# A change to a kernel

A Trainium2 kernel in raw Bass. Each change is traced through the code before it is run; then its result is given, and at the end why.

## The inputs

From the reference program:

~~~python
kernel_name = 'mk_adaln_attn_ffn_d1_seqx_r4_3b4c06'
~~~

The reference program's inputs, by name, type and shape:

~~~text
x: float32 [32, 64, 1024]
itok_B_0_2: int32 [32]
itok_B_0_7: int32 [32]
L0_cond_W: float32 [1024, 1024]
L0_cond_lora_A: float32 [5, 1024, 32]
L0_cond_lora_B_w: float32 [1024, 32]
L0_attn_w_qkv: float32 [1536, 1024]
L0_attn_b_qkv: float32 [1536]
L0_attn_w_o: float32 [1024, 1024]
L0_attn_b_o: float32 [1024]
L0_cond2_W: float32 [1024, 1024]
L0_cond2_Wr: float32 [8, 1024]
L0_cond2_A: float32 [8, 16, 1024]
L0_cond2_B: float32 [8, 1024, 16]
L0_ffn_W_base: float32 [1024, 1024]
L0_ffn_b_base: float32 [1024]
L0_ffn_W_router: float32 [8, 1024]
L0_ffn_A: float32 [8, 16, 1024]
L0_ffn_B: float32 [8, 1024, 16]
~~~

## The kernel

This version passes the check below. Parts that the changes do not touch are left out, as marked.

~~~python
import numpy as np
import concourse.bass as bass
from concourse import mybir
from collections import namedtuple
from contextlib import ExitStack
F32 = mybir.dt.float32
F32R = mybir.dt.float32r
BF16 = mybir.dt.bfloat16
I32 = mybir.dt.int32
ALU = mybir.AluOpType
ACT = mybir.ActivationFunctionType
AX = mybir.AxisListType
P = 128
BATCH, SEQ, D = 32, 64, 1024
TOK = BATCH * SEQ
UNITS = TOK // P
BPU = P // SEQ
KT = D // P
HEADS, KVH, HD = 32, 8, 32
GRP = HEADS // KVH
QUADS = KVH // 4
QKV = (HEADS + 2 * KVH) * HD
QK = (HEADS + KVH) * HD
BANK = 512
NCH = QKV // BANK
# ... lines 26 to 37 left out
def need(engine, semaphore, value):
    if isinstance(value, int) and value <= 0:
        return
    engine.wait_ge(semaphore, value)
Programs = namedtuple("Programs", "sync scalar gpsimd vector tensor")
def build(nc, a):
    with ExitStack() as ctx:
        names = {}
        def sem(name):
            if name not in names:
                names[name] = ctx.enter_context(nc.semaphore(name))
            return names[name]
        a = dict(a, attn=nc.dram_tensor("attn_scratch", (UNITS, P, KT * P), F32, kind="Internal").ap())
        psum = ctx.enter_context(nc.psum_tensor("psum", [P, 8, BANK], F32))
# ... lines 52 to 55 left out
        with ExitStack() as shared:
            _, x1, x1_out, a_raw, index = (shared.enter_context(nc.sbuf_tensor(n, shape, dt)) for n, shape, dt in (
                ("x_place", [P, 2, D], F32), ("x1", [P, D], F32), ("x1_out", [P, D], F32),
                ("a_raw", [P, BPU, KT, LR], F32), ("index", [1, BATCH], I32)))
# ... lines 60 to 93 left out
def halves(c, b):
    flat = c[:, b, :, :].rearrange("p k c -> p (k c)")
    return flat[:, 0:D], flat[:, D:2 * D]
def by_tile(flat):
    return flat.rearrange("p (k t) -> p k t", k=KT)
class Fold:
# ... lines 100 to 105 left out
        self.psum, self.ring, self.c, self.c_h, self.c_l, self.odd = psum, ring, c, c[:, 0, :, :, :], c[:, 1, :, :, :], odd
# ... lines 107 to 156 left out
    def high_half(self, act, ch, e, h):
        act.wait_ge(self.chunk_loaded[h], 16 * (ch + 1))
        act.activation(self.c_h[:, self.buffer(e), self.half(h), :], self.raw_chunk(h), ACT.Copy).then_inc(self.chunk_high, 1)
# ... lines 160 to 162 left out
    def high_w(self, act, k):
        act.wait_ge(self.w_loaded[k], 16)
        act.activation(self.w_h[:, k, :], self.w_raw[k], ACT.Copy).then_inc(self.w_high, 1)
    def high_lora(self, act):
        act.wait_ge(self.lb_loaded, 16)
        act.wait_ge(self.w_low, KT)
        for r in range(0, self.high_cols, self.lr):
            last = act.activation(self.lb_h[:, :, r:r + self.lr], self.lb_raw, ACT.Copy)
        last.then_inc(self.lb_high, 1)
    def high_out(self, act, i, j, e, width, src):
        dst = self.out_h(i, j, e, width) if i < KT else self.lora_h(j, e, width)
        act.activation(dst, src, ACT.Copy).then_inc(self.out_high, 1)
    def copy_side(self, act, ch, e, i, width):
# ... lines 176 to 178 left out
        act.activation(self.sums[:, i % self.GROUP, 0:width], self.tile_ps(e, i, 2 * width)[:, width:2 * width], ACT.Copy).then_inc(self.copied, 1)
# ... lines 180 to 205 left out
    def low_half(self, dve, ch, e, h):
        dve.wait_ge(self.chunk_high, 2 * ch + h + 1)
        high = self.c_h[:, self.buffer(e), self.half(h), :]
        dve.tensor_tensor(self.c_l[:, self.buffer(e), self.half(h), :], self.raw_chunk(h), high.bitcast(F32), ALU.subtract).then_inc(self.chunk_low, 1)
# ... lines 210 to 212 left out
    def low_lora(self, dve):
# ... lines 214 to 221 left out
        dve.tensor_tensor(low, self.lb_raw, high, ALU.subtract).then_inc(self.lb_low, 1)
    def low_out(self, dve, i, j, e, width, src):
        pairs = [(self.out_l(i, j, e, width), self.out_h(i, j, e, width), src)] if i < KT else self.lora_l(j, e, width, src)
        for lo, hi, part in pairs:
            last = dve.tensor_tensor(lo, part, hi.bitcast(F32), ALU.subtract)
# ... lines 227 to 245 left out
    def add_up(self, dve, e, i, width):
        dve.wait_ge(self.copied, i + 1)
        total = self.sums[:, i % self.GROUP, 0:width]
        dve.tensor_tensor(total, self.tile_ps(e, i, width), total, ALU.add).then_inc(self.summed, 1)
    def low_w(self, dve, k):
        dve.wait_ge(self.w_high, k + 1)
        dve.tensor_tensor(self.w_l[:, k, :], self.w_raw[k], self.w_h[:, k, :].bitcast(F32), ALU.subtract).then_inc(self.w_low, 1)
    def products(self, pe, out, i, k, e, width, start, only=None, beside=False):
# ... lines 254 to 298 left out
def fold_qkv(nc, a, sem, keep, psum, ring, c, lb_h):
    def sb(name, shape, dt=F32R, stack=keep):
        return stack.enter_context(nc.sbuf_tensor(name, shape, dt))
# ... lines 302 to 304 left out
    p1_h, p1_l = sb("p1_h", [P, chunks - 1, KT, FCH]), sb("p1_l", [P, chunks - 1, KT, FCH])
    end_h, end_l = sb("end_h", [P, KT, FCH + BPU * LR]), sb("end_l", [P, KT, FCH + BPU * LR])
    pb = sb("pb", [P, QKV])
    with ExitStack() as st:
        w_h, w_l = sb("w_h", [P, KT, D], stack=st), sb("w_l", [P, KT, D], stack=st)
        lb_l = sb("lb_l", [P, KT, P], stack=st)
# ... lines 311 to 326 left out
def folding_qkv(fold, sem, begin_next):
# ... lines 328 to 330 left out
    left, right = slice(0, BANK), slice(BANK, D)
# ... lines 332 to 345 left out
    def scalar(act):
        act.wait_ge(lead_in, 16)
        act.activation(high[:, 0:1, :], raw[:, 0:1, :], ACT.Copy).then_inc(lead_high, 1)
        act.wait_ge(w0_in, 16)
        act.activation(fold.w_h[:, 0, left], fold.w_raw[0][:, left], ACT.Copy).then_inc(w0_high, 1)
        act.wait_ge(fold.w_loaded[0], 16)
        act.activation(fold.w_h[:, 0, right], fold.w_raw[0][:, right], ACT.Copy).then_inc(fold.w_high, 1)
        act.wait_ge(fold.chunk_loaded[0], 16)
        act.activation(high[:, 1:HALF, :], raw[:, 1:HALF, :], ACT.Copy).then_inc(fold.chunk_high, 1)
# ... lines 355 to 364 left out
    def vector(dve):
        dve.wait_ge(lead_high, 1)
        dve.tensor_tensor(low[:, 0:1, :], raw[:, 0:1, :], high[:, 0:1, :].bitcast(F32), ALU.subtract).then_inc(lead_low, 1)
        fold.low_w(dve, 0)
        dve.wait_ge(fold.chunk_high, 1)
        dve.tensor_tensor(low[:, 1:HALF, :], raw[:, 1:HALF, :], high[:, 1:HALF, :].bitcast(F32), ALU.subtract).then_inc(fold.chunk_low, 1)
# ... lines 371 to 379 left out
        pe.wait_ge(lead_high, 1)
        pe.wait_ge(w0_high, 1)
        for n in range(3):
            if n == 1:
                pe.wait_ge(lead_low, 1)
            elif n == 2:
                pe.wait_ge(fold.w_low, 1)
            for i in range(KT):
                if n == 0 and i == KT // 2:
                    pe.wait_ge(fold.w_high, 1)
                fold.products(pe, fold.first_ps(i), i, 0, 0, FCH, i < fold.FIRST, n)
        pe.wait_ge(fold.chunk_low, 1)
    def tensor(pe):
        lead(pe)
        for k in range(1, KT):
            fold.first(pe, k)
        fold.first_lora(pe)
        fold.later(pe)
    return Programs(sync, scalar, gpsimd, vector, tensor)
def load_unit(sp, sem, a, ring, u, half):
    cols = slice(half * HALF * P, (half + 1) * HALF * P)
    sp.dma_start(ring[:, 3, cols], a["x_t"][bass.ds(u, 1), :, half * HALF:(half + 1) * HALF, :]
                 .rearrange("o p k t -> (o p) (k t)")).then_inc(sem(f"x_in{half}"), 16)
def attention(nc, a, sem, keep, psum, ring, c_h, c_l, a_raw, index, fold1, fold2):
    def sb(name, shape, dt=F32):
        return keep.enter_context(nc.sbuf_tensor(name, shape, dt))
    w_h, w_l, pb = fold1.weights_h, fold1.weights_l, fold1.pb
    x_raw = by_tile(ring[:, 3, :])
    x_h, x_l = (by_tile(part) for part in halves(c_h, 0))
    a_h, a_l = (w[1][:, :, FCH:FCH + BPU * LR] for w in (w_h, w_l))
    low4 = sb("low4", [P, 4, LR])
    lows = sb("lows", [P, P], F32R)
    qkv = sb("qkv", [P, QKV])
    b_bc = sb("b_bc", [P, QKV])
    NH = HEADS + KVH
    rot_t = sb("rot_t", [P, 2, NH, HD // 2])
    roped = sb("roped", [P, NH, HD // 2, 2])
    q_h, q_l = (sb(n, [P, BPU, QUADS * GRP, SEQ], F32R) for n in ("q_h", "q_l"))
    keys = sb("keys", [P, QUADS * P])
    k_h, k_l = (sb(n, [P, QUADS, BPU, 4, SEQ], F32R) for n in ("k_h", "k_l"))
    v_hl = sb("v_hl", [P, 2, QUADS, 2, 2, HD], F32R)
    vb_h, vb_l = (sb(n, [P, BPU, QUADS, 2, 4, HD], F32R) for n in ("vb_h", "vb_l"))
    prob = sb("prob", [P, BPU, 2, KVH, SEQ])
    smax, ssum, sinv = (sb(n, [P, BPU, 2, KVH]) for n in ("smax", "ssum", "sinv"))
    pt_h, pt_l = (sb(n, [P, QUADS, 2, 2, P], F32R) for n in ("pt_h", "pt_l"))
    attn = ring[:, 2, :].rearrange("p (k b t) -> p k b t", k=KT, b=BPU)
# ... lines 426 to 439 stand in the diff
    half_done = sem("half_done")
    low_copied, low_t, low_high, low_ready = sem("low_copied"), sem("low_t"), sem("low_high"), sem("low_ready")
    qkv_done, qkv_out = sem("qkv_done"), sem("qkv_out")
    bank_out, low_done = sem("bank_out"), sem("low_done")
    rot_re, rot_im, rotated = sem("rot_re"), sem("rot_im"), sem("rotated")
# ... lines 445 to 457 stand in the diff
        return t_ps[:, turn, at * P:(at + n) * P].rearrange("p (n b t) -> p n b t", n=n, b=BPU)
    def diag(vb, b, h):
        flat = vb[h * SEQ:(h + 1) * SEQ, b, :, :, :, :].rearrange("p q j c d -> p q (j c d)")
        return flat.rearrange("p q (m d) -> p q m d", d=HD)[:, :, h:h + 7:6, :]
    TURNS = [(0, ["k0", "k1", 0, 1]), (1, [2, 3, 4, 5]), (0, [6, 7])]
    def steps(engine, step):
        step(0, True, False, False, True)
        step(1, True, True, False, True)
        with engine.Fori(2, UNITS - 1) as u:
            step(u, True, True, True, True)
        step(UNITS - 1, True, True, True, False)
        step(UNITS, False, True, True, False)
        step(UNITS + 1, False, False, True, False)
    def ks(half):
        return slice(half * HALF, (half + 1) * HALF)
    def sync(sp):
        def load_x(u):
            for half in range(2):
                need(sp, x_low, 2 * u + half - 1)
                load_unit(sp, sem, a, ring, u, half)
        def load_a(u):
            need(sp, a_low, u)
            for b in range(BPU):
                lab = sp.value_load(index[0:1, bass.ds(u * BPU + b, 1)], min_val=0, max_val=LAB - 1)
                sp.dma_start(a_raw[:, b, :, :], a["lora_a"][bass.ds(lab, 1), :, :, :].rearrange("o p k r -> (o p) k r")).then_inc(a_in, 16)
        def step(u, main, score, value, nxt):
            w = u - 2
            if nxt:
                load_x(u + 1)
                load_a(u + 1)
            if score and not value:
                sp.wait_ge(fold2.chunk_low, 2)
                for k in range(fold2.early):
                    fold2.load_w(sp, k)
            if score and not main:
                sp.wait_ge(half_done, 2 * UNITS)
                for k in range(fold2.early, KT):
                    fold2.load_w(sp, k)
                sp.wait_ge(x_low, 2 * UNITS)
                fold2.load_lora(sp)
                sp.wait_ge(fold2.w_low, fold2.early)
                for h in range(2):
                    fold2.load_chunk(sp, 1, h)
            if value:
                sp.wait_ge(pv_out, 2 * w + 2)
                sp.dma_start(a["attn"][bass.ds(w, 1), :, :].rearrange("o p c -> (o p) c"),
# ... lines 504 to 508 left out
        sp.dma_start(index[:, :], a["labeler"]).then_inc(index_in, 16)
        sp.wait_ge(index_in, 16)
        load_a(0)
        sp.wait_ge(fold1.done, fold1.TILES * fold1.chunks)
        for dst, src in consts:
            sp.dma_start(dst, src).then_inc(const_in, 16)
# ... lines 515 to 518 left out
    def high_x(act, u, half):
        act.wait_ge(x_in[half], 16 * (u + 1))
        need(act, half_done, 2 * u + half - 1)
        act.activation(x_h[:, ks(half), :], x_raw[:, ks(half), :], ACT.Copy).then_inc(x_high, 1)
    def high_a(act, u):
        act.wait_ge(a_in, 32 * (u + 1))
        need(act, low_done, u)
        act.activation(a_h[:, :, :].rearrange("p k (b r) -> p b k r", b=BPU), a_raw[:, :, :, :], ACT.Copy).then_inc(a_high, 1)
# ... lines 527 to 530 left out
    def scalar(act):
        def queries(v, turn, at, n0, n1):
            return act.activation(q_h[:, :, n0:n1, :].rearrange("p b n t -> p n b t"), q_ps(turn, at, n1 - n0), ACT.Copy)
        def values_out(w, b):
            act.wait_ge(pv_done, 2 * w + b + 1)
            if b == 0:
                need(act, stored, 16 * w)
            act.activation(attn[:, :, b, :], s_ps[:, b, :].rearrange("p (k t) -> p k t", k=KT), ACT.Copy).then_inc(pv_out, 1)
        def probs_high(w, b):
            act.wait_ge(pt_done, 2 * w + b + 1)
            act.activation(pt_h[:, :, :, :, :].rearrange("p q j g t -> p q (j g t)"), t_ps[:, :, :], ACT.Copy).then_inc(pt_high, 1)
        def exp_scores(v, b, sums):
            act.wait_ge(s_sub, 2 * v + b + 1)
            if sums:
                for g in range(2):
                    for c in range(KVH):
                        last = act.activation(prob[:, 0, g, c, :], prob[:, 0, g, c, :], ACT.Exp, scale=SCALE, accum_out=ssum[:, 0, g, c:c + 1])
            else:
                last = act.activation(prob[:, b, :, :, :], prob[:, b, :, :, :], ACT.Exp, scale=SCALE)
            last.then_inc(s_exp, 1)
        def step(u, main, score, value, nxt):
# ... lines 552 to 554 left out
            if score:
                act.wait_ge(qkv_out, v + 1)
                act.activation(v_hl[:, 0, :, :, :, :].rearrange("p q j h d -> p (q j h d)"), qkv[:, QK:QKV], ACT.Copy).then_inc(v_high, 1)
# ... lines 558 to 567 left out
                        fold2.high_w(act, 3)
                    else:
                        fold2.high_chunk(act, 1, 1)
                values_out(w, 1)
            if score:
                act.wait_ge(qk_t, 3 * v + 1)
                need(act, k_low, v)
                act.activation(keys[:, :], t_ps[:, 0, 0:QUADS * P], ACT.Copy).then_inc(k_out, 1)
                queries(v, 0, 2, 0, 2).then_inc(qk_high, 1)
                act.wait_ge(qk_t, 3 * v + 2)
                queries(v, 1, 0, 2, 6).then_inc(qk_high, 1)
                act.wait_ge(k_out, v + 1)
                for c in range(4):
                    act.activation(k_h[:, :, :, c, :].rearrange("p q b t -> p (q b) t"), k_tiles(), ACT.Copy, scale=hmask[:, c:c + 1]).then_inc(k_high, 1)
                act.wait_ge(qk_t, 3 * v + 3)
                queries(v, 0, 0, 6, 8).then_inc(qk_high, 1)
                act.wait_ge(v_high, v + 1)
                act.wait_ge(vb_zero, 2)
                need(act, pv_done, 2 * v)
                for b in range(BPU):
                    for h in range(2):
                        last = act.activation(diag(vb_h, b, h), v_hl[b * SEQ:(b + 1) * SEQ, 0, :, :, h, :].bitcast(F32), ACT.Copy)
                last.then_inc(vb_high, 1)
                if not main:
                    fold2.high_w(act, 4)
            if nxt:
                high_x(act, u + 1, 0)
            if score:
                if not main:
                    fold2.high_w(act, 5)
                    fold2.high_w(act, 6)
                exp_scores(v, 0, main)
                if not main:
                    fold2.high_w(act, 7)
                exp_scores(v, 1, False)
            if main:
                act.wait_ge(low_done, u + 1)
                for b in range(BPU):
                    rows = slice(b * SEQ, (b + 1) * SEQ)
                    last = act.activation(low4[rows, :, :], down_ps[rows, b * LR:(b + 1) * LR].unsqueeze(1).to_broadcast([SEQ, 4, LR]), ACT.Copy, scale=LORA_SCALE)
                last.then_inc(low_copied, 1)
                act.wait_ge(low_t, u + 1)
                act.activation(lows[:, :], low_ps, ACT.Copy).then_inc(low_high, 1)
            if nxt:
                high_a(act, u + 1)
                high_x(act, u + 1, 1)
            elif main:
# ... lines 615 to 622 stand in the diff
        def split_x(u, half):
            pool.wait_ge(x_high, 2 * u + half + 1)
            pool.tensor_tensor(x_l[:, ks(half), :], x_raw[:, ks(half), :], x_h[:, ks(half), :].bitcast(F32), ALU.subtract).then_inc(x_low, 1)
        def split_a(u):
            pool.wait_ge(a_high, u + 1)
            pool.tensor_tensor(a_l[:, :, :].rearrange("p k (b r) -> p b k r", b=BPU), a_raw[:, :, :, :],
                               a_h[:, :, :].bitcast(F32).rearrange("p k (b r) -> p b k r", b=BPU), ALU.subtract).then_inc(a_low, 1)
        def normalise(v, b):
            pool.wait_ge(s_inv, 2 * v + b + 1)
            rows = prob[:, b, :, :, :].rearrange("p g c k -> p (g c) k")
            pool.tensor_tensor(rows, rows, sinv[:, b, :, :].rearrange("p g c -> p (g c)").unsqueeze(2).to_broadcast([P, 2 * KVH, SEQ]),
                               ALU.mult).then_inc(s_norm, 1)
        def step(u, main, score, value, nxt):
            v = u - 1
            if score:
                pool.wait_ge(rot_re, v + 1)
                pool.tensor_tensor(roped[:, :, :, 0], roped[:, :, :, 0], rot_t[:, 0, :, :], ALU.subtract).then_inc(rotated, 1)
                pool.wait_ge(rot_im, v + 1)
                pool.tensor_tensor(roped[:, :, :, 1], roped[:, :, :, 1], rot_t[:, 1, :, :], ALU.add).then_inc(rotated, 1)
            if nxt:
                split_x(u + 1, 0)
            if score:
                normalise(v, 0)
            if nxt:
                split_a(u + 1)
                split_x(u + 1, 1)
            if score:
                normalise(v, 1)
        split_x(0, 0)
        split_a(0)
        split_x(0, 1)
        pool.wait_ge(fold1.done, fold1.TILES * fold1.chunks)
        pool.memset(vb_h[:, :, :, :, :, :].bitcast(F32), 0.0).then_inc(vb_zero, 1)
        pool.memset(vb_l[:, :, :, :, :, :].bitcast(F32), 0.0).then_inc(vb_zero, 1)
        steps(pool, step)
    def vector(dve):
        def rotate(v, part):
            pairs = qkv[:, 0:QK].rearrange("p (h i two) -> p h i two", i=HD // 2, two=2)
            for n, (dst, table) in enumerate(((roped[:, :, :, part], (cos, sin)[part]), (rot_t[:, part, :, :], (sin, cos)[part]))):
                last = dve.tensor_tensor(dst, pairs[:, :, :, n], table[:, :].unsqueeze(1).to_broadcast([P, NH, HD // 2]), ALU.mult)
            last.then_inc((rot_re, rot_im)[part], 1)
        def probs_low(w, b):
            dve.wait_ge(pt_high, 2 * w + b + 1)
            dve.tensor_tensor(pt_l[:, :, :, :, :].rearrange("p q j g t -> p q (j g t)"), t_ps[:, :, :],
                              pt_h[:, :, :, :, :].bitcast(F32).rearrange("p q j g t -> p q (j g t)"), ALU.subtract).then_inc(pt_low, 1)
        def queries(v, turn, at, n0, n1):
            dve.tensor_tensor(q_l[:, :, n0:n1, :].rearrange("p b n t -> p n b t"), q_ps(turn, at, n1 - n0),
                              q_h[:, :, n0:n1, :].bitcast(F32).rearrange("p b n t -> p n b t"), ALU.subtract).then_inc(qk_low, 1)
        def flat(b):
            return prob[:, b, :, :, :].rearrange("p g c k -> p (g c) k")
        def row(t, b):
            return t[:, b, :, :].rearrange("p g c -> p (g c)")
        def inverse_sum(v, b, summed=False):
            dve.wait_ge(s_exp, 2 * v + b + 1)
            if not summed:
                dve.tensor_reduce(row(ssum, b), flat(b), AX.X, ALU.add).then_inc(s_sum, 1)
                dve.wait_ge(s_sum, UNITS + b if isinstance(v, int) and v == UNITS - 1 else v + 1)
            dve.reciprocal(row(sinv, b), row(ssum, b)).then_inc(s_inv, 1)
        def step(u, main, score, value, nxt):
            v, w = u - 1, u - 2
            if value:
                if score and not main:
                    fold2.low_w(dve, 0)
                probs_low(w, 0)
            if score:
                dve.wait_ge(qkv_out, v + 1)
                dve.wait_ge(const_in, 16 * len(consts))
                need(dve, rotated, 2 * v)
                need(dve, qk_t, 3 * v)
                rotate(v, 0)
                rotate(v, 1)
                dve.wait_ge(v_high, v + 1)
                dve.tensor_tensor(v_hl[:, 1, :, :, :, :].rearrange("p q j h d -> p (q j h d)"), qkv[:, QK:QKV],
                                  v_hl[:, 0, :, :, :, :].rearrange("p q j h d -> p (q j h d)").bitcast(F32), ALU.subtract).then_inc(v_low, 1)
            if value and not score:
                inverse_sum(w, 1)
                fold2.low_w(dve, 7)
                fold2.low_lora(dve)
            if score and not main:
                fold2.low_w(dve, 1)
            if value:
                probs_low(w, 1)
            if score and not main:
                fold2.low_w(dve, 2)
                fold2.low_w(dve, 3)
            if value and not score:
                fold2.low_chunk(dve, 1, 1)
            if score:
                dve.wait_ge(qk_high, 3 * v + 1)
                queries(v, 0, 2, 0, 2)
                dve.wait_ge(qk_high, 3 * v + 2)
                queries(v, 1, 0, 2, 6)
                for c in range(4):
                    dve.wait_ge(k_high, 4 * v + c + 1)
                    last = dve.scalar_tensor_tensor(k_l[:, :, :, c, :].rearrange("p q b t -> p (q b) t"), k_tiles(), hmask[:, c:c + 1],
                                                    k_h[:, :, :, c, :].bitcast(F32).rearrange("p q b t -> p (q b) t"), ALU.mult, ALU.subtract)
                last.then_inc(k_low, 1)
                dve.wait_ge(qk_high, 3 * v + 3)
                queries(v, 0, 0, 6, 8)
                dve.wait_ge(v_low, v + 1)
                dve.wait_ge(vb_zero, 2)
                need(dve, pv_done, 2 * v)
                for b in range(BPU):
                    for h in range(2):
                        last = dve.tensor_copy(diag(vb_l, b, h), v_hl[b * SEQ:(b + 1) * SEQ, 1, :, :, h, :].bitcast(F32))
# ... lines 728 to 748 stand in the diff
                dve.wait_ge(low_high, u + 1)
                rows = slice(2 * LR, 3 * LR)
                dve.tensor_tensor(lows[rows, :], low_ps[rows, :], lows[rows, :].bitcast(F32), ALU.subtract).then_inc(low_ready, 1)
                need(dve, v_high, u)
                need(dve, v_low, u)
                need(dve, rot_im, u)
                dve.wait_ge(const_in, 16 * len(consts))
                for n in range(NCH):
                    dve.wait_ge(qkv_done, NCH * u + n + 1)
                    to, bias = (t[:, n * BANK:(n + 1) * BANK].rearrange("p (o c) -> p o c", o=2) for t in (qkv, b_bc))
                    dve.tensor_tensor(to, out[n] if n < NCH - 1 else psum[:, 2:4, 0:FCH], bias, ALU.add).then_inc(bank_out if n < NCH - 1 else qkv_out, 1)
        fold2.low_chunk(dve, 0, 0)
        steps(dve, step)
    def tensor(pe):
        PASSES = ((x_h, w_h), (x_h, w_l), (x_l, w_h))
        def moving(w, n, k):
            chunks, end = w
            return chunks[:, 2 * n:2 * n + 2, k, :] if n < 2 else chunks[:, 4, k, :] if n == 2 else end[:, k, :]
        def parts(k):
            every = range(len(PASSES))
            if k == 0:
                return [[(n, p) for n in pieces for p in every] for pieces in ((0,), (1,), (2, 3))]
            if k < KT - 1:
                return [[(n, p) for n in range(4)] for p in every]
            rest = [[(n, p) for n in range(3)] for p in every]
            return [[(3, p) for p in every] + rest[0]] + rest[1:]
        def project(u, k, part):
            if k % HALF == 0 and part == 0:
                pe.wait_ge(x_low, 2 * u + k // HALF + 1)
            if k == 0 and part == 0:
                pe.wait_ge(a_low, u + 1)
            if isinstance(u, int) and u == 0 and part == 0:
                pe.wait_ge(fold1.out_low, (fold1.chunks - 1) * fold1.TILES + max(k + 1, 2 * fold1.GROUP))
            for n, p in parts(k)[part]:
                first = k == 0 and p == 0
                if first and n < NCH - 1:
                    need(pe, bank_out, (NCH - 1) * (u - 1) + n + 1)
                elif first:
                    need(pe, qkv_out, u)
                to = out[n] if n < 3 else psum[:, 3, 0:FCH + BPU * LR]
                sx, w = PASSES[p]
                mm = pe.matmul(to, sx[:, k, :], moving(w, n, k), start=first, stop=False, skip_group_check=True)
                if k == KT - 1 and n == 3 and p == len(PASSES) - 1:
                    mm.then_inc(low_done, 1)
            if k == KT - 1 and part == 0:
                transpose_down(u)
            if k % HALF == HALF - 1 and part == len(PASSES) - 1:
                mm.then_inc(half_done, 1)
        def transpose_qk(v, turns):
            if 0 in turns:
                pe.wait_ge(rotated, 2 * v + 2)
                need(pe, pt_low, 2 * v)
            flat = roped[:, :, :, :].rearrange("p h i two -> p (h i two)")
            for turn in turns:
                to, tiles = TURNS[turn]
                if turn == 2:
                    pe.wait_ge(qk_low, 3 * v + 1)
                for at, n in enumerate(tiles):
                    col = (QUADS * GRP + int(n[1]) if isinstance(n, str) else n) * P
                    mm = pe.transpose(t_ps[:, to, at * P:(at + 1) * P], flat[:, col:col + P], ident[:, :])
                mm.then_inc(qk_t, 1)
        def scores(v, b):
            if b == 0:
# ... lines 812 to 831 stand in the diff
                    for g in range(2):
                        at = (j * 2 + g) * P
                        c = q * 4 + j * 2
                        mm = pe.transpose(t_ps[:, q, at:at + P], prob[:, b, g, c:c + 2, :].rearrange("p c k -> p (c k)"), ident[:, :])
            mm.then_inc(pt_done, 1)
        def attend(v, b):
            pe.wait_ge(pt_high, 2 * v + b + 1)
# ... lines 839 to 845 stand in the diff
                    pe.wait_ge(pt_low, 2 * v + b + 1)
                for q in range(QUADS):
                    for j in range(2):
                        mm = pe.matmul(s_ps[:, b, q * 4 * SEQ:(q + 1) * 4 * SEQ], vv[:, b, q, j, :, :].rearrange("p c d -> p (c d)"),
                                       pp[:, q, j, :, :].rearrange("p g t -> p (g t)"), start=n == 0, stop=pp is pt_l and j == 1, skip_group_check=True)
                        n += 1
            mm.then_inc(pv_done, 1)
# ... lines 853 to 860 stand in the diff
            pe.wait_ge(low_ready, u + 1)
            for n in range(4):
                cols = pb[:, n * BANK:(n + 1) * BANK].rearrange("p (o c) -> p o c", o=2) if n < 2 else pb[:, (n + 2) * FCH:(n + 3) * FCH]
                mm = pe.matmul(out[n], lows[:, :], cols, start=False, stop=True, skip_group_check=True)
                if n != 2:
# ... lines 866 to 874 stand in the diff
            fold2.first(pe, KT - 2)
            attend(v, 0)
            fold2.first(pe, KT - 1)
            transpose_p(v, 1)
            pe.wait_ge(pv_out, 2 * v + 1)
            fold2.first_lora(pe)
            attend(v, 1)
        def step(u, main, score, value, nxt):
            if not main and not score:
                last_values()
                return
            for k in range(KT):
                for part in range(3):
                    for what, back, which in (BESIDE_FIRST if score and not value else BESIDE).get((k, part), []):
                        if (back == 1 and score) or (back == 2 and value):
                            what(u - back, which)
                    if main:
                        project(u, k, part)
                if not main and k < KT - 2:
                    if k == 0:
                        pe.wait_ge(qkv_out, UNITS)
                    fold2.first(pe, k)
            if main:
                up(u)
        steps(pe, step)
        pe.wait_ge(pv_out, 2 * UNITS)
    return Programs(sync, scalar, gpsimd, vector, tensor), begin
def fold_ffn(nc, a, sem, keep, psum, ring, c, wo_raw):
    def sb(name, shape, dt=F32R):
        return keep.enter_context(nc.sbuf_tensor(name, shape, dt))
    early = [wo_raw[:, 1, :], ring[:, 0, :], ring[:, 1, :]]
    with nc.sbuf_tensor("w2_raw", [P, KT - len(early), D], F32) as raw:
        w_raw = early + [raw[:, k, :] for k in range(KT - len(early))]
    g_h, g_l = sb("g_h", [P, FOUT]), sb("g_l", [P, FOUT])
    lb_h, lb_l = sb("lb2_h", [P, KT, P]), sb("lb2_l", [P, KT, P])
    spare = sb("spare", [P, (KT - 1) * D - 2 * FOUT - 2 * KT * P], F32)
    sums, spare = spare[:, 0:Fold.GROUP * GATED].rearrange("p (n c) -> p n c", c=GATED), spare[:, Fold.GROUP * GATED:]
    w_h, w_l = sb("w2_h", [P, KT, D]), sb("w2_l", [P, KT, D])
    fr_h, fr_l = sb("fr_h", [P, KT, FCOLS]), sb("fr_l", [P, KT, FCOLS])
    def part(fr):
        return lambda i, j, e, w: fr[:, i, bass.ds((2 * j + e) * FCH, w)] if w == FCH else fr[:, i, FOUT:FCOLS]
    def up(g):
        return lambda j, e, w: g[:, bass.ds((2 * j + e) * FCH, w)]
    fold = Fold(sem, "f2", psum, ring, c, 1, a["w_2"], a["last_t"], a["b2_up"], GATED,
                w_raw, w_h, w_l, lb_h, lb_l, part(fr_h), part(fr_l), up(g_h),
                lambda j, e, w, src: [(up(g_l)(j, e, w), up(g_h)(j, e, w), src)], sums)
    fold.fr_h, fold.fr_l, fold.g_h, fold.g_l, fold.spare, fold.early = fr_h, fr_l, g_h, g_l, spare, len(early)
# ... lines 922 to 956 left out
def feed_forward(nc, a, sem, keep, psum, ring, c_h, c_l, wo_raw, x1, x1_out, fold2):
    def sb(name, shape, dt=F32):
        return keep.enter_context(nc.sbuf_tensor(name, shape, dt))
    used = [0]
    def take(*shape, dt=F32):
        at, used[0] = used[0], used[0] + int(np.prod(shape))
        assert used[0] <= fold2.spare.shape[1]
        flat = fold2.spare[:, at:used[0]]
        flat = flat if dt is F32 else flat.bitcast(dt)
        return flat if len(shape) == 1 else flat.rearrange("p (m n) -> p m n", m=shape[0])
# ... lines 967 to 974 left out
    ident = take(P)
    before = take(EXP, EXP)
    experts = take(EXP)
    lang, lang_f = take(UNITS, dt=I32), take(UNITS)
    lang_bias = sb("lang_bias", [P, UNITS, EXP])
    lg, ex, rank, pick, gate = (sb(n, [P, EXP]) for n in ("lg", "ex", "rank", "pick", "gate"))
    above, ties = sb("above", [P, EXP, EXP]), sb("ties", [P, EXP, EXP])
    top, total, share = sb("top", [P, 1]), sb("total", [P, 1]), sb("share", [P, 1])
    z = sb("z", [P, EXP, ER])
# ... lines 984 to 1001 left out
    consts = [(bo_bc[:, :], a["b_o"].partition_broadcast(P)), (bb_bc[:, :], a["b_base"].partition_broadcast(P)),
              (ident[:, :], a["ident"]), (before[:, :, :].rearrange("p e j -> p (e j)"), a["before"]), (experts[:, :], a["experts"])]
    consts += [(lang[b * SEQ:(b + 1) * SEQ, :], a["language"][b, :].partition_broadcast(SEQ)) for b in range(BPU)]
# ... lines 1005 to 1014 left out
    def sync(sp):
# ... lines 1016 to 1020 left out
        for dst, src in consts:
# ... lines 1022 to 1032 left out
        def step(u, main, gating, nxt):
# ... lines 1034 to 1043 left out
            elif gating:
                for n in range(2):
                    cols = slice(n * BANK, (n + 1) * BANK)
# ... lines 1047 to 1050 left out
    def high_attn(act, u, half):
        act.wait_ge(at_in[half], 16 * (u + 1))
        need(act, wo_done, 2 * u)
        act.activation(at_h[:, ks(half), :], at_raw[:, ks(half), :], ACT.Copy).then_inc(at_high, 1)
    def high_weight(act, n):
        at, times = weight_slot(n)
        act.wait_ge(w_in[at], 16 * times)
        act.activation(weights[n][0], weight_piece(ring, wo_raw, a, n)[0], ACT.Copy).then_inc(w_high, 1)
    def low_weight(dve, n):
        dve.wait_ge(w_high, n + 1)
        dve.tensor_tensor(weights[n][1], weight_piece(ring, wo_raw, a, n)[0], weights[n][0].bitcast(F32), ALU.subtract).then_inc(w_low, 1)
# ... lines 1062 to 1071 left out
    def scalar(act):
        def gated(v, r):
# ... lines 1074 to 1076 left out
            act.activation(zt_h[:, :], z_ps[:, 0:P], ACT.Copy).then_inc(z_high, 1)
        def step(u, main, gating, nxt):
# ... lines 1079 to 1082 left out
            if main:
                for half in range(2):
                    act.wait_ge(x1_t, 2 * u + half + 1)
                    act.activation(x1t_h[:, ks(half), :].rearrange("p k t -> p (k t)"), x_ps[:, half, :], ACT.Copy).then_inc(x1_high, 1)
# ... lines 1087 to 1096 left out
    def gpsimd(pool):
        def split_attn(u, half):
            pool.wait_ge(at_high, 2 * u + half + 1)
            pool.tensor_tensor(at_l[:, ks(half), :], at_raw[:, ks(half), :], at_h[:, ks(half), :].bitcast(F32), ALU.subtract).then_inc(at_low, 1)
        def bias_x(u):
            pool.wait_ge(x_in, 16 * (u + 1))
            pool.tensor_tensor(x_raw, x_raw, bo_bc[:, :], ALU.add).then_inc(x_bias, 1)
        def step(u, main, gating, nxt):
            if main:
                pool.wait_ge(x1_ready, 2 * u + 2)
                need(pool, out_stored, 16 * u)
                pool.tensor_tensor(x1_out[:, :], x1[:, :], bb_bc[:, :], ALU.add).then_inc(x1_biased, 1)
# ... lines 1109 to 1112 left out
        pool.wait_ge(consts_in, 16 * len(consts))
# ... lines 1114 to 1117 left out
    def vector(dve):
        dve.wait_ge(consts_in, 16 * len(consts))
        dve.tensor_copy(lang_f[:, :], lang[:, :]).then_inc(lang_step, 1)
        dve.wait_ge(lang_step, 1)
        dve.tensor_tensor(lang_bias[:, :, :], experts[:, :].unsqueeze(1).to_broadcast([P, UNITS, EXP]),
                          lang_f[:, :].unsqueeze(2).to_broadcast([P, UNITS, EXP]), ALU.is_equal).then_inc(lang_step, 1)
# ... lines 1124 to 1128 left out
        def route(v, r):
# ... lines 1130 to 1137 left out
            if r == 0:
                dve.wait_ge(f_done, v + 1)
                link(dve.tensor_tensor(lg[:, :], logits, lang_bias[:, bass.ds(v, 1), :].rearrange("p o e -> p (o e)"), ALU.add))
# ... lines 1141 to 1143 left out
            link(dve.tensor_reduce(top[:, :], lg[:, :], AX.X, ALU.max))
            link(dve.tensor_scalar(ex[:, :], lg[:, :], top[:, :], None, ALU.subtract))
            mine = lg[:, :].unsqueeze(2).to_broadcast([P, EXP, EXP])
            other = lg[:, :].unsqueeze(1).to_broadcast([P, EXP, EXP])
# ... lines 1148 to 1150 left out
            link(dve.tensor_tensor(above[:, :, :], above[:, :, :], ties[:, :, :], ALU.add))
            link(dve.tensor_reduce(rank[:, :], above[:, :, :], AX.X, ALU.add))
            dve.wait_ge(route_exp, 2 * v + r + 1)
            link(dve.scalar_tensor_tensor(pick[:, :], rank[:, :], 1.5, ex[:, :], ALU.is_lt, ALU.mult))
            link(dve.tensor_reduce(total[:, :], pick[:, :], AX.X, ALU.add))
            link(dve.reciprocal(share[:, :], total[:, :]))
            link(dve.tensor_scalar(gate[:, :], pick[:, :], share[:, :], MOE_SCALE, ALU.mult, ALU.mult))
            link(dve.tensor_tensor(z[:, :, :], down.rearrange("p (e r) -> p e r", e=EXP),
                                   gate[:, :].unsqueeze(2).to_broadcast([P, EXP, ER]), ALU.mult))
            assert count[0] == ROUTE_STEPS
            dve.wait_ge(z_high, 2 * v + r + 1)
            dve.tensor_tensor(zt_l[:, :], z_ps[:, 0:P], zt_h[:, :].bitcast(F32), ALU.subtract).then_inc(z_low, 1)
        def residual(u, half):
            dve.wait_ge(wo_done, 2 * u + half + 1)
            if half == 0:
                dve.wait_ge(x_bias, u + 1)
                need(dve, x1_biased, u)
                need(dve, x1_t, 2 * u)
            cols = slice(half * BANK, (half + 1) * BANK)
            dve.tensor_tensor(x1[:, cols], w_ps[:, half, :], x_raw[:, cols], ALU.add).then_inc(x1_ready, 1)
        def split_x1(u, half):
            dve.wait_ge(x1_high, 2 * u + half + 1)
            dve.tensor_tensor(x1t_l[:, ks(half), :].rearrange("p k t -> p (k t)"), x_ps[:, half, :],
                              x1t_h[:, ks(half), :].rearrange("p k t -> p (k t)").bitcast(F32), ALU.subtract).then_inc(x1_low, 1)
        def step(u, main, gating, nxt):
# ... lines 1176 to 1187 left out
            if gating:
                dve.wait_ge(x1_biased, v + 1)
                for n in range(2):
                    cols = slice(n * BANK, (n + 1) * BANK)
                    dve.wait_ge(base_done, 2 * v + n + 1)
                    dve.tensor_tensor(x1_out[:, cols], b_ps[:, n, :], x1_out[:, cols], ALU.add).then_inc(out_ready, 1)
# ... lines 1194 to 1199 left out
    def tensor(pe):
        def project(u, n, k):
# ... lines 1202 to 1205 left out
            if k == 0:
                need(pe, x1_ready, 2 * u - 1 + n)
            for s, w in ((at_h, wo_h), (at_h, wo_l), (at_l, wo_h)):
                mm = pe.matmul(w_ps[:, n, :], s[:, k, :], w[:, k, n * BANK:(n + 1) * BANK],
# ... lines 1210 to 1212 left out
        def transpose_z(v, r):
            pe.wait_ge(route_step, (v * 2 + r + 1) * ROUTE_STEPS)
            need(pe, z_low, 2 * v + r)
            pe.transpose(z_ps[:, 0:P], z[:, :, :].rearrange("p e r -> p (e r)"), ident[:, :]).then_inc(z_t, 1)
        def second_up(v):
            pe.wait_ge(z_low, 2 * v + 1)
            for n in (2, 0, 1):
                cols = slice(n * BANK, min((n + 1) * BANK, FOUT))
# ... lines 1221 to 1225 left out
        def last_up(v):
            pe.wait_ge(z_low, 2 * v + 2)
            for n in range(2):
                for s, w in ((zt_h, bf_h), (zt_h, bf_l), (zt_l, bf_h)):
                    mm = pe.matmul(b_ps[:, n, :], s[:, :], w[:, n * BANK:(n + 1) * BANK], start=False, stop=s is zt_l)
                mm.then_inc(base_done, 1)
        def transpose_x1(u, half):
            pe.wait_ge(x1_ready, 2 * u + half + 1)
            need(pe, x1_low, 2 * u - 1 + half)
            for k in range(half * HALF, (half + 1) * HALF):
                at = (k % HALF) * P
                mm = pe.transpose(x_ps[:, half, at:at + P], x1[:, k * P:(k + 1) * P], ident[:, :])
            mm.then_inc(x1_t, 1)
        def piece(u, n, k):
            for s, w in ((x1t_h, fr_h), (x1t_h, fr_l), (x1t_l, fr_h)):
                first = k == 0 and s is x1t_h and w is fr_h
                if first and n < 2:
                    need(pe, out_ready, 2 * u - 1 + n)
                cols = slice(n * BANK, min((n + 1) * BANK, FCOLS))
# ... lines 1245 to 1247 left out
        def forward_last(u):
            need(pe, route_step, 2 * u * ROUTE_STEPS)
# ... lines 1250 to 1269 left out
        def forward(u):
            need(pe, route_step, 2 * u * ROUTE_STEPS)
# ... lines 1272 to 1313 left out
        pe.wait_ge(consts_in, 16 * len(consts))
        steps(pe, step)
    return Programs(sync, scalar, gpsimd, vector, tensor), begin, (high_first, low_first)
def kernel(**inputs):
# ... lines 1318 to 1325 left out
    return r.results[0]["out"].reshape(BATCH, SEQ, D)
def layout(x):
    def by_k(w):
        return w.reshape(KT, P, -1).transpose(1, 0, 2)
    def heads_first(w):
        w = w.reshape(QUADS, 4, GRP, HD, -1)
# ... lines 1332 to 1340 left out
    pos = (np.arange(P) % SEQ).astype(np.float32)
    inv = np.float32(1.0) / np.float32(10000.0) ** (np.arange(0, HD, 2, dtype=np.float32) / np.float32(HD))
    ang = (pos[:, None] * inv[None, :]).astype(np.float32)
    mask_l = np.zeros((P, P), np.float32)
    mask_l[np.arange(P) % SEQ, np.arange(P)] = 1
    mask_r = np.zeros((P, KVH, SEQ), np.float32)
    mask_r[:SEQ] = np.where(np.arange(SEQ)[:, None] >= np.arange(SEQ)[None, :], 0.0, -1e20)[:, None, :]
    part = np.arange(P)
    out = {
# ... lines 1350 to 1352 left out
        "language": x["itok_B_0_7"].reshape(UNITS, BPU).T,
# ... lines 1354 to 1368 left out
        "ident": np.eye(P, dtype=np.float32),
        "mask_l": mask_l,
        "mask_r": mask_r.reshape(P, BANK),
        "hmask": (part[:, None] // HD == np.arange(4)[None, :]).astype(np.float32),
# ... lines 1373 to 1376 left out
~~~

## The check

Each version is built for the chip and then run in the instruction-level simulator with its race detector on. The run must end, and the outputs must be finite and agree with the reference within bounds. A version can fail by a data race, a semaphore race, a deadlock, NaN or inf, wrong values, a read of memory that it has not written, or a refusal by the build. The simulator fills memory that was never written with NaN and refuses most reads of bytes that still belong to an earlier tile.

## Change 1, to the kernel above

~~~diff
--- before.py
+++ after.py
@@ -426,14 +426,13 @@
     cos, sin = sb("cos", [P, HD // 2]), sb("sin", [P, HD // 2])
     hmask = sb("hmask", [P, 4])
     ident = sb("ident", [P, P])
-    mask_l = sb("mask_l", [P, P], BF16)
-    mask_r = sb("mask_r", [P, BANK], BF16)
-    mask_f = prob[:, 0, :, :, :].rearrange("p g c k -> p (g c k)")
+    hidden = sb("hidden", [P, SEQ])
     out = [psum[:, n, :].rearrange("p (o c) -> p o c", o=2) for n in range(2)] + [psum[:, 2, 0:FCH], psum[:, 3, 0:FCH]]
     down_ps = psum[:, 3, FCH:FCH + BPU * LR]
     s_ps, t_ps = psum[:, 4:6, :], psum[:, 6:8, :]
+    scores_ps = (s_ps, t_ps)
     low_ps = t_ps[:, 1, 0:P]
-    const_in, index_in, mask_ready = sem("const_in"), sem("index_in"), sem("mask_ready")
+    const_in, index_in = sem("const_in"), sem("index_in")
     x_in = [sem("x_in0"), sem("x_in1")]
     a_in = sem("a_in")
     x_high, x_low, a_high, a_low = sem("x_high"), sem("x_low"), sem("a_high"), sem("a_low")
@@ -445,13 +444,13 @@
     qk_t, qk_high, qk_low = sem("qk_t"), sem("qk_high"), sem("qk_low")
     k_out, k_high, k_low = sem("k_out"), sem("k_high"), sem("k_low")
     v_high, v_low, vb_zero, vb_high, vb_low = (sem(n) for n in ("v_high", "v_low", "vb_zero", "vb_high", "vb_low"))
-    s_done, s_max, s_sub, s_exp, s_sum, s_inv, s_norm = (
-        sem(n) for n in ("s_done", "s_max", "s_sub", "s_exp", "s_sum", "s_inv", "s_norm"))
+    s_done, s_masked, s_max, s_sub, s_exp, s_sum, s_inv, s_norm = (
+        sem(n) for n in ("s_done", "s_masked", "s_max", "s_sub", "s_exp", "s_sum", "s_inv", "s_norm"))
     pt_done, pt_high, pt_low = sem("pt_done"), sem("pt_high"), sem("pt_low")
     pv_done, pv_out, stored = sem("pv_done"), sem("pv_out"), sem("attn_stored")
     consts = [(b_bc[:, :], a["b_qkv"].partition_broadcast(P)), (cos[:, :], a["cos"]), (sin[:, :], a["sin"]),
-              (hmask[:, :], a["hmask"]), (ident[:, :], a["ident"]), (mask_f[:, BANK:BANK + P], a["mask_l"]),
-              (mask_f[:, 0:BANK], a["mask_r"])]
+              (hmask[:, :], a["hmask"]), (ident[:, :], a["ident"])]
+    consts += [(hidden[b * SEQ:(b + 1) * SEQ, :], a["mask_r"][0:SEQ, 0:SEQ]) for b in range(BPU)]
     def k_tiles():
         return keys[:, :].rearrange("p (n t) -> p n t", t=SEQ)
     def q_ps(turn, at, n):
@@ -615,8 +614,6 @@
                 act.wait_ge(half_done, 2 * UNITS)
                 fold2.high_w(act, 0)
         act.wait_ge(const_in, 16 * len(consts))
-        act.activation(mask_r[:, :], mask_f[:, 0:BANK], ACT.Copy)
-        act.activation(mask_l[:, :], mask_f[:, BANK:BANK + P], ACT.Copy).then_inc(mask_ready, 1)
         fold2.high_chunk(act, 0, 0)
         steps(act, step)
     def gpsimd(pool):
@@ -728,21 +725,23 @@
                 last.then_inc(vb_low, 1)
                 if not main:
                     fold2.low_w(dve, 4)
-                scores = s_ps[:, :, :].rearrange("p g (c k) -> p (g c) k", k=SEQ)
                 def less_max(b):
+                    scores = scores_ps[b].rearrange("p g (c k) -> p (g c) k", k=SEQ)
                     dve.wait_ge(s_done, 2 * v + b + 1)
-                    dve.tensor_reduce(row(smax, b), scores, AX.X, ALU.max).then_inc(s_max, 1)
+                    dve.tensor_tensor(flat(b), scores, hidden[:, :].unsqueeze(1).to_broadcast([P, 2 * KVH, SEQ]), ALU.add).then_inc(s_masked, 1)
+                    dve.wait_ge(s_masked, 2 * v + b + 1)
+                    dve.tensor_reduce(row(smax, b), flat(b), AX.X, ALU.max).then_inc(s_max, 1)
                     dve.wait_ge(s_max, 2 * v + b + 1)
-                    dve.tensor_tensor(flat(b), scores, row(smax, b).unsqueeze(2).to_broadcast([P, 2 * KVH, SEQ]), ALU.subtract).then_inc(s_sub, 1)
+                    dve.tensor_tensor(flat(b), flat(b), row(smax, b).unsqueeze(2).to_broadcast([P, 2 * KVH, SEQ]), ALU.subtract).then_inc(s_sub, 1)
                 less_max(0)
                 if main:
                     less_max(1)
                     inverse_sum(v, 0, True)
                 else:
+                    less_max(1)
                     fold2.low_w(dve, 5)
                     inverse_sum(v, 0)
                     fold2.low_w(dve, 6)
-                    less_max(1)
             if score and main:
                 inverse_sum(v, 1)
             if main:
@@ -812,20 +811,19 @@
                 pe.wait_ge(qk_low, 3 * v + 3)
                 pe.wait_ge(k_low, v + 1)
                 need(pe, pv_out, 2 * v)
-            else:
-                pe.wait_ge(s_sub, 2 * v + 1)
             for g in range(2):
-                pe.matmul(s_ps[:, g, :], mask_l[:, :], mask_r[:, :], start=True, stop=False)
                 for q in range(QUADS):
-                    o = s_ps[:, g, q * 4 * SEQ:(q + 1) * 4 * SEQ]
+                    o = scores_ps[b][:, g, q * 4 * SEQ:(q + 1) * 4 * SEQ]
                     cols = slice(q * GRP + 2 * g, q * GRP + 2 * g + 2)
                     for n, (qq, kk) in enumerate(((q_h, k_h), (q_h, k_l), (q_l, k_h))):
                         mm = pe.matmul(o, qq[:, b, cols, :].rearrange("p g t -> p (g t)"), kk[:, q, b, :, :].rearrange("p c t -> p (c t)"),
-                                       start=False, stop=q == QUADS - 1 and n == 2)
+                                       start=n == 0, stop=n == 2)
             mm.then_inc(s_done, 1)
         def transpose_p(v, b):
             pe.wait_ge(s_norm, 2 * v + b + 1)
-            if b == 1:
+            if b == 0:
+                pe.wait_ge(s_masked, 2 * v + 2)
+            else:
                 pe.wait_ge(pt_low, 2 * v + 1)
             for q in range(QUADS):
                 for j in range(2):
@@ -839,7 +837,7 @@
             if b == 0:
                 pe.wait_ge(vb_high, v + 1)
                 pe.wait_ge(vb_low, v + 1)
-                pe.wait_ge(s_sub, 2 * v + 2)
+                pe.wait_ge(s_masked, 2 * v + 1)
             n = 0
             for vv, pp in ((vb_h, pt_h), (vb_l, pt_h), (vb_h, pt_l)):
                 if pp is pt_l:
@@ -853,8 +851,8 @@
         def transpose_down(u):
             if isinstance(u, int) and u == 0:
                 pe.wait_ge(const_in, 16 * len(consts))
-                pe.wait_ge(mask_ready, 1)
                 pe.wait_ge(fold1.out_low, fold1.chunks * fold1.TILES)
+            need(pe, s_masked, 2 * u)
             pe.wait_ge(low_copied, u + 1)
             pe.transpose(low_ps, low4[:, :, :].rearrange("p n r -> p (n r)"), ident[:, :]).then_inc(low_t, 1)
         def up(u):
@@ -866,9 +864,9 @@
                     mm.then_inc(qkv_done, 1)
         BESIDE = {(0, 0): [(transpose_p, 2, 0)], (1, 0): [(attend, 2, 0), (transpose_p, 2, 1)],
                   (2, 1): [(attend, 2, 1), (transpose_qk, 1, (0, 1))], (3, 1): [(transpose_qk, 1, (2,))],
-                  (4, 0): [(scores, 1, 0)], (5, 1): [(scores, 1, 1)]}
+                  (4, 0): [(scores, 1, 0)], (5, 0): [(scores, 1, 1)]}
         BESIDE_FIRST = {(3, 1): [(transpose_qk, 1, (0, 1))], (4, 1): [(transpose_qk, 1, (2,))],
-                        (5, 0): [(scores, 1, 0)], (6, 1): [(scores, 1, 1)]}
+                        (5, 0): [(scores, 1, 0)], (6, 0): [(scores, 1, 1)]}
         def last_values():
             v = UNITS - 1
             transpose_p(v, 0)
~~~

### Trace

1. The hunks in order.
   - (a) `mask_l`, `mask_r` and `mask_f` go. `hidden [P, SEQ]` F32 arrives, with `scores_ps = (s_ps, t_ps)`. `mask_ready` goes.
   - (b) `s_masked` is new. `consts` drops two loads and gains two into `hidden`.
   - (c) The scalar prologue loses both mask copies.
   - (d) `less_max(b)` reads `scores_ps[b]`, adds `hidden` into `flat(b)` and subtracts the maximum in place. In the last branch `less_max(1)` moves ahead of `fold2.low_w(dve, 5)`.
   - (e) `scores` loses the mask matmul and the `s_sub` wait. Block 1 goes to banks 6 and 7, and `start` becomes `n == 0`. `transpose_p(v, 0)` gains an `s_masked` wait.
   - (f) `attend` waits for `s_masked` instead of `s_sub`.
   - (g) `transpose_down` drops `mask_ready` and gains `need(pe, s_masked, 2 * u)`.
   - (h) `scores(.., 1)` moves from part 1 to part 0 of k=5 (k=6 in the first step).

2. Does `hidden` hold the right mask before its first read? The old matmul with `mask_l[p % 64, p] = 1` added `mask_r[p % 64, :]` to partition p. Columns 0:64 of `mask_r` are one copy of the 64-key row, repeated for each head. Loading rows 0:64 into partitions 0:64 and 64:128 gives the same mask. Score partitions are `(g t)`, two groups of 64 queries, so position is p % 64 as required. The list was 5+2 = 7 entries and is 5+2 = 7 now, so full arrival is 112. The vector queue waits for 112 before `rotate`, ahead of `less_max`. Both `hidden` halves are written under that name, and 112 means that all seven DMAs have landed.

3. Operands and space. Per partition, 256 + 1024 bytes go and 256 arrive, a net 1024 fewer. The masked add has one PSUM input (`scores`), one SBUF input (`hidden`, broadcast by a zero step) and an SBUF output, so the Trainium skill's PSUM page, which allows a VectorE instruction one PSUM tensor input, is met. Shapes are [128, 16, 64] on all sides. `prob` no longer receives the staged masks; its first write is now the masked add. One semaphore leaves and one arrives.

4. Do the accumulation groups in one bank destroy each other? For g=0, q=0 writes columns 0:256 with start, none, stop; then q=1 starts on 256:512. That second start clears the written bits of the bank. The PSUM page states that bits are cleared and not data, and q=0 has had its third product by then. Both halves stand complete, and q=1 overwrites and accumulates in its own columns.

5. Are banks 6 and 7 free when `scores(v, 1)` writes them? Their users in `attention` are `transpose_qk`, `transpose_p` and `low_ps`. `scores(v, 0)`, earlier on the tensor queue, waits for `qk_low >= 3v+3`. The third `queries` on the vector queue follows `qk_high >= 3v+3`, so scalar and vector reads of all three turns are over, the `keys` copy among them. The previous unit's probabilities: `transpose_qk` waited for `pt_low >= 2v`, and `probs_low` follows `pt_high`. `low_ps` of step u-1: `up(u-1)` waited for `low_ready >= u`, whose instruction follows `low_high`. At u=1, `pt_low` 0 is skipped because nothing was there. The destination is free on every trip.

6. Are the block 1 scores read before banks 6 and 7 are overwritten? The only PSUM read is now the add that increments `s_masked`; the reduce and the subtraction use `flat(b)`. The next writer in a main step is `transpose_down(u)` at k=7 into bank 7.
   - u=0 has no scores and `need` skips 0.
   - u=1 waits for 2, which is v=0 blocks 0 and 1.
   - u=9 waits for 18 = 2*8+2.
   - u=UNITS-1=15 waits for 30.

   Bank 6 is next written by `transpose_p(w, 0)`, which waits for 2w+2. For w=15 that is 32, reached in step 16. A bank conflict between the add and a transpose is closed.

7. Banks 4 and 5. `attend(w, 0)` now waits for `s_masked >= 2w+1`, the one read of the block 0 scores. Block 1 is no longer there, so dropping 2w+2 loses nothing here. `scores(v, 0)` waits for `pv_out >= 2v`, so the output of `attend(v-1, 1)` has been copied. While the vector engine reads banks 4 and 5, `scores(v, 1)` writes 6 and 7. These are different banks.

8. Could the earlier write of `flat(b)` hit a reader of the previous unit? The add for (v, b) follows `s_done >= 2v+b+1`. In the same step the tensor queue ran `transpose_p(v-1, b)` at k=0 or 1, before those scores; the TensorE page says matmuls complete in program order. Pool and scalar uses of that block precede `s_norm`, which `transpose_p` waited for. The write is ordered after them all.

9. Is the vector chain waited through on its own engine? Add, wait `s_masked`; reduce, wait `s_max`; subtract in place. Counts for v=3 are 7 then 8, in block order. The in-place subtraction uses identical element patterns on both sides, and the reduce has completed. Scalar waits for `s_sub`, still 2v+b+1. This read-after-write, which the skill warns about on one VectorE queue, has its semaphore.

10. Does the new wait in `transpose_down` hang? `low_done` is incremented just before it. To reach `less_max(1)`, the vector queue needs `pt_high`, `qk_high`, `k_high`, `v_low`, `pv_done >= 2v` and `s_done`; their tensor producers stand at k=0..5 (or 6 at u=1). `less_max(1)` needs nothing from scalar's exponent. Scalar's `high_x(u+1, 0)` needs `half_done >= 2u+1`, set at k=3. The wait at k=7 can be met.

11. Last score step, u=16: `less_max(1)` before `low_w(5)`. Could the tensor queue need weight 5 before `scores(15, 1)`? That call runs in part 0 of k=5, while `fold2.first(pe, 5)` comes after part 2. By then `first` has used weights 0 to 4, and `low_w(4)` precedes `less_max(0)`. `s_sum` stays right: 15 before, then `inverse_sum(15, 0)` waits for 16, and block 1 for 17. The body of `first` is left out, but `first(0)` already runs among transposes and `attend`, and this change does not touch it.

12. Removed waits. `mask_ready` guarded only the mask tiles. `const_in` remains in `transpose_down(0)` for `ident`, and on scalar for `hmask`. The dropped `s_sub` wait in `scores(.., 1)` guarded banks 4 and 5, which block 1 no longer uses.

13. The riskiest new access is the vector read of block 1 scores in banks 6 and 7 against the `low_ps` transpose. `need(pe, s_masked, 2 * u)` closes it, and `s_masked >= 2v+2` closes the later transposes. The allocator's layout after the 1 KiB shift rests on lines left out, a small remainder. The forecast is a pass.

Verdict before the run: it passes the check (chance of passing: 87 in 100).

### Result

The version passed the check. It also gave the right result on a Trainium2 chip.

## Why change 1 passed

A near version failed with a data race:

~~~text
PsumBankConflict: PSUM bank conflict (core 0): PE WRITE(psum) and the earlier DVE READ(psum) both use PSUM bank 6, partitions 0-31, and nothing orders them: the earlier instruction is DVE instruction #578 and engine PE is only synchronized with DVE instructions through #576.
Prior Instruction I-2046 : DVE TensorTensor wait:S[s_done]>=32 out=[dt.float32@prob_set+1024:[[2048, 128], [1, 1024]]] in=[dt.float32@psum_set+3072:[[4096, 128], [1, 1024]], dt.float32@hidden_set:[[64, 128], [0, 16], [1, 64]]] op=AluOpType.add  update:S[s_masked]++1
[cut]
~~~

From that version to this one:

~~~diff
--- before.py
+++ after.py
@@ -739,8 +739,8 @@
                     inverse_sum(v, 0, True)
                 else:
+                    less_max(1)
                     fold2.low_w(dve, 5)
                     inverse_sum(v, 0)
                     fold2.low_w(dve, 6)
-                    less_max(1)
             if score and main:
                 inverse_sum(v, 1)
@@ -822,5 +822,7 @@
         def transpose_p(v, b):
             pe.wait_ge(s_norm, 2 * v + b + 1)
-            if b == 1:
+            if b == 0:
+                pe.wait_ge(s_masked, 2 * v + 2)
+            else:
                 pe.wait_ge(pt_low, 2 * v + 1)
             for q in range(QUADS):
~~~

The easiest place to break is block 1's scores, which now stand in banks 6 and 7, the banks that `transpose_p` writes. `transpose_p(v, 0)` already waits for `s_norm`, but where `less_max(1)` runs after `inverse_sum(v, 0)` that count does not tell that block 1's add has finished. The line `pe.wait_ge(s_masked, 2 * v + 2)` says that block 1's add has finished reading.

The near version lacked that wait and ran `less_max(1)` after `inverse_sum(v, 0)` in the last score step. Its message names a DVE add waiting for `s_done` >= 32, which is v=15, b=1. It reads `psum_set+3072`, and 3072 / 512 is bank 6. The PE write is not named; it is likely `transpose_p(15, 0)` in `last_values`, whose `s_norm` >= 31 could be met through `inverse_sum(15, 0)` alone. PE was ordered only through #576, two before the add's #578.

The passing version adds the wait and moves `less_max(1)` ahead of `inverse_sum(v, 0)`. Either edit alone was not run. The rule is in the message and in the PSUM page: a PE write and a VectorE read of the same bank and quadrant must be ordered.

The trace in hindsight. The forecast was right. Step 6 decided it: `transpose_p(w, 0)` waits for 2w+2, which is 32 for w=15, the very `s_masked` count that block 1's add completes. Step 13 named the same wait.

The recount agrees: 16 * 7 = 112, a net 1024 bytes less per partition, 30 for u=15, and `s_sum` at 15, 16 and 17. Step 11 leaned on the left-out body of `first`, and step 13 on an unseen allocation; the pass settles both for the checker. The correct result on a Trainium2 chip is reported separately.

To carry over. When scores move to PSUM banks that a later transpose reuses, check that the transpose waits for the last read of every block in those banks, not only of the block it transposes. Check the last step apart where its instruction order differs.
